# A change to a kernel

A Trainium2 kernel in Tile for eight cores. Each change is traced through the code before it is run; then its result is given, and at the end why.

## The inputs

From the reference program:

~~~python
kernel_name = 'mk_sandwich_d1_jaxref_r2_5a92f1'
~~~

The reference program's inputs, by name, type and shape, before any split over the cores:

~~~text
L0_attn_x: bfloat16 [2, 4096, 512]
L0_attn_W_qkvz: bfloat16 [512, 4096]
L0_attn_W_ba: bfloat16 [512, 16]
L0_attn_conv_w: bfloat16 [3072, 1, 4]
L0_attn_dt_bias: bfloat16 [8]
L0_attn_A_log: bfloat16 [8]
L0_attn_norm_weight: bfloat16 [128]
L0_attn_W_out: bfloat16 [1024, 512]
L0_ffn_weight: bfloat16 [512, 512]
L0_ffn_ln_gamma: bfloat16 [512]
L0_ffn_ln_beta: bfloat16 [512]
~~~

## The kernel

This version passes the check below.

~~~python
import concourse.bass as bass
import concourse.tile as tile
from concourse import mybir
BF = mybir.dt.bfloat16
F32 = mybir.dt.float32
ALU = mybir.AluOpType
ACTF = mybir.ActivationFunctionType
AX = mybir.AxisListType
PSUM = bass.MemoryType.PSUM
MESH = ("core_a", "core_b", "hbm")
GROUPS = [[0, 1, 2, 3, 4, 5, 6, 7]]
P = 128
NR = 8
LEVELS = (2, 4, 8, 16, 32, 64)
def input_shard_spec():
    return {
        "L0_attn_W_qkvz": (None, MESH),
        "L0_attn_W_ba": (None, MESH),
        "L0_attn_dt_bias": (MESH,),
        "L0_attn_A_log": (MESH,),
    }
def kernel(tc, ins, outs):
    nc = tc.nc
    ins = {k: v[tuple(slice(None) for _ in v.shape)] for k, v in ins.items()}
    x = ins["L0_attn_x"].flatten_outer_dims()
    out = outs[0]
    import contextlib
    with contextlib.ExitStack() as es:
        ep = lambda **k: es.enter_context(tc.tile_pool(**k))
        const = ep(name="const", bufs=1)
        big = ep(name="big", bufs=3)
        ln = ep(name="ln", bufs=2)
        un = ep(name="un", bufs=2)
        sc = ep(name="sc", bufs=2)
        po = ep(name="po", bufs=1)
        psA = ep(name="psA", bufs=3, space=PSUM)
        psP = ep(name="psP", bufs=1, space=PSUM)
        psI = ep(name="psI", bufs=2, space=PSUM)
        psS = ep(name="psS", bufs=2, space=PSUM)
        ident = const.tile([P, P], BF, name="ident")
        tri = const.tile([P, P], BF, name="tri")
        low = const.tile([P, P], BF, name="low")
        m1 = const.tile([P, P], BF, name="m1")
        ones = const.tile([P, P], BF, name="ones")
        onesf = const.tile([P, P], F32, name="onesf")
        nhalf = const.tile([P, 16], F32, name="nhalf")
        phalf = const.tile([P, 16], F32, name="phalf")
        nc.vector.memset(ones[:], 1.0)
        nc.vector.memset(onesf[:], 1.0)
        nc.vector.memset(nhalf[:], -0.5)
        nc.vector.memset(phalf[:], 0.5)
        nc.gpsimd.affine_select(ident[:], ones[:], pattern=[[1, P]], compare_op=ALU.is_equal, fill=0.0, base=0, channel_multiplier=-1)
        nc.gpsimd.affine_select(tri[:], ones[:], pattern=[[1, P]], compare_op=ALU.is_ge, fill=0.0, base=0, channel_multiplier=-1)
        nc.gpsimd.affine_select(low[:], ones[:], pattern=[[-1, P]], compare_op=ALU.is_gt, fill=0.0, base=0, channel_multiplier=1)
        nc.vector.memset(m1[:], -1.0)
        maskb = const.tile([P, P], BF, name="maskb")
        nc.gpsimd.memset(maskb[:], 0.0)
        nc.gpsimd.affine_select(maskb[:], maskb[:], pattern=[[1, P]], compare_op=ALU.is_ge, fill=-1e30, base=0, channel_multiplier=-1)
        m1v = m1[:].rearrange("p (n two) -> p n two", two=2)
        nc.gpsimd.affine_select(m1v, m1v, pattern=[[2, 64], [1, 2]], compare_op=ALU.is_equal, fill=0.0, base=-1, channel_multiplier=-1)
        nc.vector.memset(m1v[:, :, 0], 0.0)
        mask = {}
        for b in LEVELS:
            mk = const.tile([P, 64], BF, name=f"mask{b}")
            nc.vector.memset(mk[:], -1.0)
            v = mk[:].rearrange("p (n b) -> p n b", b=b)
            nc.gpsimd.affine_select(v, v, pattern=[[-2 * b, 64 // b], [0, b]], compare_op=ALU.is_ge, fill=0.0, base=-b, channel_multiplier=1)
            nc.gpsimd.affine_select(v, v, pattern=[[2 * b, 64 // b], [0, b]], compare_op=ALU.is_ge, fill=0.0, base=2 * b - 1, channel_multiplier=-1)
            mask[b] = mk
        pid = nc.sync.partition_id()
        row0 = pid * P + (pid // 4) * (4096 - 512)
        wq = const.tile([P, 4, 512], BF, name="wq")
        nc.scalar.dma_start(out=wq[:], in_=ins["L0_attn_W_qkvz"].rearrange("(k p) n -> p k n", p=P))
        wba = const.tile([P, 4, 2], BF, name="wba")
        nc.scalar.dma_start(out=wba[:], in_=ins["L0_attn_W_ba"].rearrange("(k p) n -> p k n", p=P))
        every = {}
        def gather(g):
            xo = ln.tile([P, 512], BF, name="xo")
            nc.sync.dma_start(out=xo[:], in_=x[bass.ds(row0 + g * 512, P), :])
            send = ln.tile([P, 4, P], BF, name="send")
            mv = ln.tile([P, 2], F32, name="mv")
            rs = ln.tile([P, 1], F32, name="rs")
            st = ln.tile([P, 6], F32, name="st")
            nc.vector.bn_stats(st[:], xo[:])
            nc.vector.bn_aggr(mv[:], st[:])
            nc.vector.tensor_scalar(rs[:], mv[:, 1:2], 1e-5, None, op0=ALU.add)
            nc.gpsimd.tensor_tensor(rs[:], rs[:], nhalf[:, :1], op=ALU.pow)
            xn = ln.tile([P, 512], BF, name="xn")
            nc.vector.tensor_scalar(xn[:], xo[:], mv[:, 0:1], rs[:, 0:1], op0=ALU.subtract, op1=ALU.mult)
            pt = psP.tile([P, 4, P], BF, name="pt", tag="p")
            for k in range(4):
                nc.tensor.transpose(pt[:, k, :], xn[:, k * P : (k + 1) * P], ident[:])
            nc.scalar.copy(send[:], pt[:])
            ev = big.tile([P, 8, 4, P], BF, name="every")
            sv = send[:].rearrange("p k t -> p (k t)")
            evv = ev[:].rearrange("p r k t -> p r (k t)")
            with tc.collective(replica_groups=GROUPS, shared_outs=[evv], sems=1, stream="ag") as cc:
                (recv,) = cc.sems
                inc = cc.remote_dma_broadcast_einops(evv, sv, remote_sem=recv, repeat="R p f -> S p R f")
                cc.wait_inc(recv, inc, acquire=[evv])
            every[g] = ev
        gather(0)
        gather(1)
        cwb = const.tile([P, 3, 4], BF, name="cwb")
        pid2 = nc.sync.partition_id()
        for s in range(3):
            nc.sync.dma_start(out=cwb[:, s, :], in_=ins["L0_attn_conv_w"][bass.ds(pid2 * P + s * 1024, P), 0, :])
        cwf = const.tile([P, 3, 4], F32, name="cwf")
        nc.vector.tensor_copy(cwf[:], cwb[:])
        diag = const.tile([P, 3, 4, P], BF, name="diag")
        for s in range(3):
            for j in range(4):
                nc.vector.tensor_scalar(diag[:, s, j, :], ident[:], cwf[:, s, j : j + 1], None, op0=ALU.mult)
        dtb = const.tile([P, 2], BF, name="dtb")
        nc.scalar.dma_start(out=dtb[:, 0:1], in_=ins["L0_attn_dt_bias"].unsqueeze(0).to_broadcast([P, 1]))
        nc.scalar.dma_start(out=dtb[:, 1:2], in_=ins["L0_attn_A_log"].unsqueeze(0).to_broadcast([P, 1]))
        dtf = const.tile([P, 2], F32, name="dtf")
        nc.vector.tensor_copy(dtf[:], dtb[:])
        nea = const.tile([P, 1], F32, name="nea")
        nc.scalar.activation(nea[:], dtf[:, 1:2], ACTF.Exp)
        nc.vector.tensor_scalar(nea[:], nea[:], -1.0, None, op0=ALU.mult)
        wo = const.tile([P, 8, 512], BF, name="wo")
        nc.scalar.dma_start(out=wo[:], in_=ins["L0_attn_W_out"].rearrange("(h p) n -> p h n", p=P))
        nwb = const.tile([P, 1], BF, name="nwb")
        nc.scalar.dma_start(out=nwb[:], in_=ins["L0_attn_norm_weight"].unsqueeze(1))
        nwf = const.tile([P, 1], F32, name="nwf")
        nc.vector.tensor_copy(nwf[:], nwb[:])
        wos = wo
        nc.vector.tensor_scalar(wos[:], wo[:], nwf[:], None, op0=ALU.mult)
        wf = po.tile([P, 4, 512], BF, name="wf", tag="eo", bufs=2)
        nc.scalar.dma_start(out=wf[:], in_=ins["L0_ffn_weight"].rearrange("(k p) n -> p k n", p=P))
        lgb = const.tile([P, 2, 512], BF, name="lgb")
        nc.scalar.dma_start(out=lgb[:, 0, :], in_=ins["L0_ffn_ln_gamma"].unsqueeze(0).to_broadcast([P, 512]))
        nc.scalar.dma_start(out=lgb[:, 1, :], in_=ins["L0_ffn_ln_beta"].unsqueeze(0).to_broadcast([P, 512]))
        wsum = const.tile([P, 1], F32, name="wsum")
        nc.vector.tensor_reduce(wsum[:], wf[:].rearrange("p k n -> p (k n)"), axis=AX.X, op=ALU.add, apply_absolute_value=True)
        pb = psA.tile([P, 1], F32, name="pb", tag="a")
        nc.tensor.matmul(pb[:], lhsT=onesf[:], rhs=wsum[:], start=True, stop=True)
        fbeta = const.tile([P, 1], F32, name="fbeta")
        nc.vector.tensor_scalar(fbeta[:], pb[:], 1.0 / (512 * 512), None, op0=ALU.mult)
        thr = const.tile([P, 2], F32, name="thr")
        nc.vector.tensor_scalar(thr[:, 0:1], fbeta[:], 1e-5, 0.5, op0=ALU.add, op1=ALU.mult)
        nc.vector.tensor_scalar(thr[:, 1:2], fbeta[:], 1e-5, -0.5, op0=ALU.add, op1=ALU.mult)
        fb128 = const.tile([P, 1], F32, name="fb128")
        nc.vector.tensor_scalar(fb128[:], fbeta[:], 1.0 / 128.0, None, op0=ALU.mult)
        wneg = const.tile([P, 4, 512], BF, name="wneg")
        wt = wneg
        nc.vector.tensor_scalar(wneg[:], wf[:], thr[:, 1:2], None, op0=ALU.is_lt)
        nc.vector.scalar_tensor_tensor(wt[:], wf[:], thr[:, 0:1], wneg[:], op0=ALU.is_gt, op1=ALU.subtract)
        Yb = [const.tile([P, 8, P], BF, name=f"Y{b}") for b in LEVELS]
        for t in Yb:
            nc.gpsimd.memset(t[:], 0.0)
        Sf = const.tile([P, 2, P], F32, name="Sf")
        nc.vector.memset(Sf[:], 0.0)
        Sb0 = sc.tile([P, 2, P], BF, name="Sb")
        nc.vector.memset(Sb0[:], 0.0)
        state = {"Sb": Sb0, "silu": None}
        def bc(ap, n=8):
            return ap.unsqueeze(2).to_broadcast([P, n, P])
        def b8(t):
            return t[:].unsqueeze(1).to_broadcast([P, 8, P])
        def scalars(g):
            ev = every[g]
            pba = psA.tile([P, 8, 2], F32, name="pba", tag="a")
            for r in range(8):
                for k in range(4):
                    nc.tensor.matmul(pba[:, r, :], lhsT=ev[:, r, k, :], rhs=wba[:, k, :], start=(k == 0), stop=(k == 3))
            xa = un.tile([P, 8], F32, name="xa")
            nc.vector.tensor_scalar(xa[:], pba[:, :, 1], dtf[:, 0:1], None, op0=ALU.add)
            ab = un.tile([P, 2, 8], F32, name="ab")
            nc.vector.scalar_tensor_tensor(ab[:, 0, :], xa[:], -1.0, xa[:], op0=ALU.mult, op1=ALU.max)
            nc.vector.tensor_copy(ab[:, 1, :], pba[:, :, 0])
            with contextlib.ExitStack() as st:
                if state["silu"] is not None:
                    st.enter_context(tc.issue_after(state["silu"].ins))
                pre_ = nc.scalar.preload_act_table_set("natural_log_exp_and_others")
            with tc.issue_after(pre_.ins):
                nc.scalar.activation(ab[:], ab[:], ACTF.Exp, scale=-1.0)
                lnv = un.tile([P, 8], F32, name="lnv")
                nc.scalar.activation(lnv[:], ab[:, 0, :], ACTF.Ln, bias=1.0)
                beta = un.tile([P, 8], F32, name="beta")
                nc.vector.tensor_scalar(beta[:], ab[:, 1, :], 1.0, None, op0=ALU.add)
                nc.vector.reciprocal(beta[:], beta[:])
                nc.vector.scalar_tensor_tensor(xa[:], xa[:], 0.0, lnv[:], op0=ALU.max, op1=ALU.add)
                gb = un.tile([P, 8], BF, name="gb")
                nc.vector.tensor_scalar(gb[:], xa[:], nea[:], None, op0=ALU.mult)
                pg = psA.tile([P, 3, 8], F32, name="pg", tag="a")
                for q, w in enumerate((tri, low, ones)):
                    nc.tensor.matmul(pg[:, q, :], lhsT=w[:], rhs=gb[:], start=True, stop=True)
                ng = un.tile([P, 8], F32, name="ng")
                nc.vector.tensor_scalar(ng[:], pg[:, 0, :], -1.0, None, op0=ALU.mult)
                eg = un.tile([P, 3, 8], F32, name="eg", bufs=4)
                nc.scalar.activation(eg[:], pg[:], ACTF.Exp)
                neG = un.tile([P, 8], F32, name="neG", bufs=4)
                nc.vector.tensor_scalar(neG[:], eg[:, 0, :], -1.0, None, op0=ALU.mult)
                D = un.tile([P, 8, P], BF, name="D")
                last = None
                for hh in range(2):
                    pd = psA.tile([P, 4, P], F32, name="pd", tag="a")
                    nc.tensor.matmul(pd[:], lhsT=ident[:], rhs=maskb[:].unsqueeze(1).to_broadcast([P, 4, P]), start=True, stop=False)
                    for t in range(4):
                        r = hh * 4 + t
                        nc.tensor.matmul(pd[:, t, :], lhsT=gb[:, r : r + 1].to_broadcast([P, P]), rhs=tri[:], start=False, stop=(t == 3))
                    for t in range(4):
                        r = hh * 4 + t
                        last = nc.scalar.activation(D[:, r, :], pd[:, t, :], ACTF.Exp, bias=ng[:, r : r + 1])
            return dict(beta=beta, D=D, eG=eg[:, 0, :], eR=eg[:, 1, :], eL=eg[:, 2, :], neG=neG[:], last=last)
        prevpj = [None, None]
        def proj(g, d, gate):
            ev = every[g]
            kq = un.tile([P, 8, 2, P], BF, name="kq", bufs=3)
            vT = un.tile([P, 8, P], BF, name="vT", bufs=1)
            zs = un.tile([P, 8, P], BF, name="zs", bufs=3)
            pjs = [un.tile([P, 3, 512], BF, name="pj", tag=f"pj{b}") for b in range(2)]
            for s in (1, 0, 2):
                for b in range(2):
                    r0 = b * 4
                    pj = pjs[b]
                    pp = psA.tile([P, 512], F32, name="pp", tag="a")
                    for k in range(4):
                        nc.tensor.matmul(pp[:], lhsT=wq[:, k, s * P : (s + 1) * P], rhs=ev[:, r0 : r0 + 4, k, :], start=(k == 0), stop=(k == 3))
                    nc.scalar.copy(pj[:, s, :], pp[:])
                for b in range(2):
                    r0 = b * 4
                    pj = pjs[b]
                    pc = psA.tile([P, 512], F32, name="pc", tag="a")
                    for j in (3, 2, 1, 0):
                        m = 3 - j
                        prev = prevpj[b]
                        fin = j == 0
                        nc.tensor.matmul(pc[:, m:512], lhsT=diag[:, s, j, :], rhs=pj[:, s, 0 : 512 - m], start=(j == 3), stop=(fin and prev is None))
                        if m and prev is not None:
                            nc.tensor.matmul(pc[:, 0:m], lhsT=diag[:, s, j, :], rhs=prev[:, s, 512 - m : 512], start=False, stop=fin)
                    dst = vT[:, r0 : r0 + 4, :] if s == 2 else kq[:, r0 : r0 + 4, 1 - s, :]
                    with tc.issue_after(gate.ins):
                        nc.scalar.activation(dst, pc[:].rearrange("p (t c) -> p t c", t=4), ACTF.Silu)
            for b in range(2):
                prevpj[b] = pjs[b]
                pz = psA.tile([P, 4, P], F32, name="pz", tag="a")
                for t in range(4):
                    for k in range(4):
                        nc.tensor.matmul(pz[:, t, :], lhsT=ev[:, b * 4 + t, k, :], rhs=wq[:, k, 384:512], start=(k == 0), stop=(k == 3))
                with tc.issue_after(gate.ins):
                    state["silu"] = nc.scalar.activation(zs[:, b * 4 : b * 4 + 4, :], pz[:], ACTF.Silu)
            sq = un.tile([P, 8, 2, P], BF, name="sq", bufs=1)
            nc.vector.tensor_tensor(sq[:], kq[:], kq[:], op=ALU.mult)
            pn = psA.tile([P, 2, 8], F32, name="pn", tag="a")
            for t in range(8):
                for s in range(2):
                    nc.tensor.matmul(pn[:, s, t : t + 1], lhsT=sq[:, t, s, :], rhs=ones[:, 0:1], start=True, stop=True)
            ke = un.tile([P, 8], F32, name="ke")
            qe = un.tile([P, 8], F32, name="qe", bufs=3)
            nc.vector.tensor_scalar(ke[:], pn[:, 0, :], 1e-6, None, op0=ALU.add)
            nc.vector.tensor_scalar(qe[:], pn[:, 1, :], 1e-6, 128e-6, op0=ALU.add, op1=ALU.mult)
            sk = un.tile([P, 8], F32, name="sk")
            nc.gpsimd.tensor_tensor(sk[:], ke[:], phalf[:, :8], op=ALU.pow)
            cc_ = un.tile([P, 8], F32, name="cc", bufs=3)
            nc.vector.reciprocal(cc_[:], ke[:])
            nc.vector.tensor_tensor(cc_[:], cc_[:], d["beta"][:], op=ALU.mult)
            kd = un.tile([P, 8, P], BF, name="kd", bufs=3)
            vs = un.tile([P, 8, P], BF, name="vs", bufs=3)
            ptk = psA.tile([P, 8, P], BF, name="ptk", tag="a")
            for t in range(8):
                nc.tensor.transpose(ptk[:, t, :], kq[:, t, 0, :], ident[:])
            for t in range(8):
                nc.scalar.activation(kd[:, t, :], ptk[:, t, :], ACTF.Copy, scale=d["eR"][:, t : t + 1])
            A = un.tile([P, 8, P], BF, name="A")
            at = un.tile([P, 8, P], BF, name="at", bufs=3)
            for hh in range(2):
                pk = psA.tile([P, 4, P], F32, name="pk", tag="a")
                for t in range(4):
                    r = hh * 4 + t
                    nc.tensor.matmul(pk[:, t, :], lhsT=kq[:, r, 0, :], rhs=kq[:, r, 0, :], start=True, stop=True)
                for t in range(4):
                    r = hh * 4 + t
                    nc.vector.scalar_tensor_tensor(A[:, r, :], pk[:, t, :], cc_[:, r : r + 1], d["D"][:, r, :], op0=ALU.mult, op1=ALU.mult)
                pq = psA.tile([P, 4, P], F32, name="pq", tag="a")
                for t in range(4):
                    r = hh * 4 + t
                    nc.tensor.matmul(pq[:, t, :], lhsT=kq[:, r, 0, :], rhs=kq[:, r, 1, :], start=True, stop=True)
                nc.vector.tensor_tensor(at[:, hh * 4 : hh * 4 + 4, :], pq[:], d["D"][:, hh * 4 : hh * 4 + 4, :], op=ALU.mult)
            U = un.tile([P, 8, P], BF, name="U", bufs=3)
            nc.vector.tensor_tensor(U[:], A[:], b8(m1), op=ALU.mult)
            nc.vector.tensor_tensor(U[:], U[:], b8(ident), op=ALU.add)
            ptv = psA.tile([P, 8, P], BF, name="ptv", tag="a")
            for t in range(8):
                nc.tensor.transpose(ptv[:, t, :], vT[:, t, :], ident[:])
            for t in range(8):
                nc.scalar.activation(vs[:, t, :], ptv[:, t, :], ACTF.Copy, scale=sk[:, t : t + 1])
            return dict(d, kq=kq, zs=zs, qe=qe, c=cc_, at=at, kd=kd, vs=vs, U=U, A=A)
        def invert(d):
            U, A = d["U"], d["A"]
            T = un.tile([P, 8, P], BF, name="T", bufs=1)
            ptt = psI.tile([P, 8, P], BF, name="ptt", tag="i")
            for t in range(8):
                nc.tensor.transpose(ptt[:, t, :], U[:, t, :], ident[:])
            nc.scalar.copy(T[:], ptt[:])
            for li, bs in enumerate(LEVELS):
                n = 64 // bs
                Y = Yb[li]
                half = lambda ap, o: ap.rearrange("p t (n two c) -> p t n two c", two=2, c=bs)[:, :, :, o, :]
                py = psI.tile([P, 8, n, bs], F32, name="py", tag="i")
                for t in range(8):
                    nc.tensor.matmul(py[:, t], lhsT=A[:, t, :], rhs=half(T[:], 0)[:, t], start=True, stop=True)
                if bs >= 32:
                    for i in range(n):
                        rows = slice((2 * i + 1) * bs, (2 * i + 2) * bs)
                        nc.scalar.mul(half(Y[:], 0)[rows, :, i, :], py[rows, :, i, :], -1.0)
                else:
                  nc.vector.tensor_tensor(half(Y[:], 0), py[:], mask[bs][:].rearrange("p (n c) -> p n c", c=bs).unsqueeze(1).to_broadcast([P, 8, n, bs]), op=ALU.mult)
                pu = psI.tile([P, 8, n, bs], F32, name="pu", tag="i")
                for t in range(8):
                    nc.tensor.matmul(pu[:, t], lhsT=Y[:, t, :], rhs=half(U[:], 1)[:, t], start=True, stop=True)
                if bs != 64:
                    pT = psI.tile([P, 8, n, bs], F32, name="pT", tag="i")
                    nc.tensor.matmul(pT[:], lhsT=ident[:], rhs=half(T[:], 0), start=True, stop=False)
                    for t in range(8):
                        nc.tensor.matmul(pT[:, t], lhsT=U[:, t, :], rhs=half(Y[:], 0)[:, t], start=False, stop=(t == 7))
                    nc.scalar.copy(half(T[:], 0), pT[:])
                if bs == 64:
                    nc.scalar.copy(U[0:64, :, 64:128], pu[0:64, :, 0, :])
                else:
                    nc.vector.tensor_tensor(half(U[:], 1), pu[:], half(U[:], 1), op=ALU.add)
        def scan(d):
            hs = po.tile([P, 8, P], BF, name="hs", bufs=2)
            o = un.tile([P, 8, P], BF, name="o", bufs=1)
            ov = o[:].rearrange("p (b t) c -> p b t c", b=2)
            ssq = un.tile([P, 8], F32, name="ssq")
            for t in range(4):
                Sb = state["Sb"]
                pw = psS.tile([P, 2, 2, P], F32, name="pw", tag="s")
                for b in range(2):
                    for s in range(2):
                        nc.tensor.matmul(pw[:, b, s, :], lhsT=d["kq"][:, b * 4 + t, s, :], rhs=Sb[:, b, :], start=True, stop=True)
                w = sc.tile([P, 2, P], BF, name="w")
                qs = sc.tile([P, 2, P], F32, name="qs")
                for b in range(2):
                    r = b * 4 + t
                    nc.vector.scalar_tensor_tensor(w[:, b, :], pw[:, b, 0, :], d["neG"][:, r : r + 1], d["vs"][:, r, :], op0=ALU.mult, op1=ALU.add)
                for b in range(2):
                    r = b * 4 + t
                    nc.scalar.activation(qs[:, b, :], pw[:, b, 1, :], ACTF.Copy, scale=d["eG"][:, r : r + 1])
                pv = psS.tile([P, 2, P], F32, name="pv", tag="s")
                for b in range(2):
                    nc.tensor.matmul(pv[:, b, :], lhsT=d["U"][:, b * 4 + t, :], rhs=w[:, b, :], start=True, stop=True)
                u = sc.tile([P, 2, P], BF, name="u")
                for b in range(2):
                    r = b * 4 + t
                    nc.scalar.activation(u[:, b, :], pv[:, b, :], ACTF.Copy, scale=d["c"][:, r : r + 1])
                pS = psS.tile([P, 2, 2, P], F32, name="pS", tag="s")
                for b in range(2):
                    nc.tensor.matmul(pS[:, b, 0, :], lhsT=d["kd"][:, b * 4 + t, :], rhs=u[:, b, :], start=True, stop=True)
                for b in range(2):
                    nc.tensor.matmul(pS[:, b, 1, :], lhsT=d["at"][:, b * 4 + t, :], rhs=u[:, b, :], start=True, stop=True)
                nb = sc.tile([P, 2, P], BF, name="Sb")
                for b in range(2):
                    r = b * 4 + t
                    nc.vector.scalar_tensor_tensor(nb[:, b, :], Sf[:, b, :], d["eL"][:, r : r + 1], pS[:, b, 0, :], op0=ALU.mult, op1=ALU.add)
                for b in range(2):
                    r = b * 4 + t
                    nc.vector.scalar_tensor_tensor(Sf[:, b, :], Sf[:, b, :], d["eL"][:, r : r + 1], pS[:, b, 0, :], op0=ALU.mult, op1=ALU.add)
                state["Sb"] = nb
                nc.vector.tensor_tensor(ov[:, :, t, :], pS[:, :, 1, :], qs[:], op=ALU.add)
                for b in range(2):
                    r = b * 4 + t
                    jk = sc.tile([P, P], BF, name="jk")
                    nc.scalar.activation(jk[:], o[:, r, :], ACTF.Square, accum_out=ssq[:, r : r + 1])
            s_ = un.tile([P, 8], F32, name="s_")
            nc.vector.scalar_tensor_tensor(s_[:], ssq[:], 1.0 / 128.0, d["qe"][:], op0=ALU.mult, op1=ALU.add)
            nc.gpsimd.tensor_tensor(s_[:], s_[:], nhalf[:, :8], op=ALU.pow)
            h = un.tile([P, 8, P], BF, name="h", bufs=1)
            for r in range(8):
                nc.vector.scalar_tensor_tensor(h[:, r, :], o[:, r, :], s_[:, r : r + 1], d["zs"][:, r, :], op0=ALU.mult, op1=ALU.mult)
            pth = psS.tile([P, 8, P], BF, name="pth", tag="s")
            for r in range(8):
                nc.tensor.transpose(pth[:, r, :], h[:, r, :], ident[:])
            nc.scalar.copy(hs[:], pth[:])
            return hs
        def exchange(hs):
            hr = po.tile([P, 8, P], BF, name="hr", bufs=2)
            with tc.collective(replica_groups=GROUPS, shared_outs=[hr[:]], sems=1, stream="a2a") as cc:
                (recv,) = cc.sems
                inc = cc.remote_dma_broadcast_einops(hr[:], hs[:], remote_sem=recv, rearrange="R p S f -> S p R f")
                cc.wait_inc(recv, inc, acquire=[hr[:]])
            return hr
        def post(g, hr):
            pa = psP.tile([P, 512], F32, name="pa", tag="p")
            for r in range(8):
                nc.tensor.matmul(pa[:], lhsT=hr[:, r, :], rhs=wos[:, r, :], start=(r == 0), stop=(r == 7))
            st = po.tile([P, 6], F32, name="fst")
            mv = po.tile([P, 3, 2], F32, name="fmv")
            rr = po.tile([P, 8], F32, name="frr")
            nc.vector.bn_stats(st[:], pa[:])
            nc.vector.bn_aggr(mv[:, 0, :], st[:])
            nc.vector.tensor_scalar(rr[:, 0:1], mv[:, 0, 1:2], 1e-5, None, op0=ALU.add)
            nc.gpsimd.tensor_tensor(rr[:, 0:1], rr[:, 0:1], nhalf[:, 0:1], op=ALU.pow)
            x1 = po.tile([P, 512], F32, name="x1")
            xr = po.tile([P, 512], BF, name="xr")
            nc.sync.dma_start(out=xr[:], in_=x[bass.ds(row0 + g * 512, P), :])
            nc.vector.scalar_tensor_tensor(x1[:], pa[:], rr[:, 0:1], xr[:], op0=ALU.mult, op1=ALU.add)
            nc.vector.tensor_tensor(rr[:, 6:7], mv[:, 0, 0:1], rr[:, 0:1], op=ALU.mult)
            st2 = po.tile([P, 6], F32, name="fst2")
            nc.vector.bn_stats(st2[:], x1[:])
            nc.vector.bn_aggr(mv[:, 1, :], st2[:])
            nc.vector.tensor_scalar(rr[:, 1:2], mv[:, 1, 1:2], 1.0 + 1e-3, 1e-8, op0=ALU.mult, op1=ALU.add)
            nc.gpsimd.tensor_tensor(rr[:, 1:2], rr[:, 1:2], nhalf[:, 0:1], op=ALU.pow)
            xn = po.tile([P, 512], F32, name="fxn")
            nc.vector.scalar_tensor_tensor(xn[:], x1[:], mv[:, 1, 0:1], lgb[:, 0, :], op0=ALU.subtract, op1=ALU.mult)
            nc.vector.scalar_tensor_tensor(xn[:], xn[:], rr[:, 1:2], lgb[:, 1, :], op0=ALU.mult, op1=ALU.add)
            nc.vector.tensor_reduce(rr[:, 2:3], xn[:], axis=AX.X, op=ALU.max, apply_absolute_value=True)
            nc.vector.reciprocal(rr[:, 3:4], rr[:, 2:3])
            nc.vector.tensor_scalar(rr[:, 3:4], rr[:, 3:4], 128.0, None, op0=ALU.mult)
            nc.vector.tensor_scalar(rr[:, 4:5], rr[:, 2:3], fb128[:], None, op0=ALU.mult)
            xq = po.tile([P, 512], BF, name="xq")
            nc.vector.tensor_scalar(xn[:], xn[:], rr[:, 3:4], 128.0 - 1e-5, op0=ALU.mult, op1=ALU.min)
            nc.vector.tensor_scalar(xq[:], xn[:], -128.0 + 1e-5, None, op0=ALU.max)
            ptx = psP.tile([P, 4, P], BF, name="ptx", tag="p")
            for k in range(4):
                nc.tensor.transpose(ptx[:, k, :], xq[:, k * P : (k + 1) * P], ident[:])
            xt = po.tile([P, 4, P], BF, name="xt")
            nc.scalar.copy(xt[:], ptx[:])
            py = psP.tile([P, 512], F32, name="pyf", tag="p")
            for k in range(4):
                nc.tensor.matmul(py[:], lhsT=xt[:, k, :], rhs=wt[:, k, :], start=(k == 0), stop=(k == 3))
            st3 = po.tile([P, 6], F32, name="fst3")
            nc.vector.bn_stats(st3[:], py[:])
            nc.vector.bn_aggr(mv[:, 2, :], st3[:])
            nc.vector.tensor_tensor(rr[:, 5:6], rr[:, 4:5], rr[:, 4:5], op=ALU.mult)
            nc.vector.tensor_scalar(rr[:, 5:6], rr[:, 5:6], mv[:, 2, 1:2], 1e-5, op0=ALU.mult, op1=ALU.add)
            nc.gpsimd.tensor_tensor(rr[:, 5:6], rr[:, 5:6], nhalf[:, 0:1], op=ALU.pow)
            nc.vector.tensor_tensor(rr[:, 5:6], rr[:, 5:6], rr[:, 4:5], op=ALU.mult)
            yo = po.tile([P, 512], F32, name="yo", tag="fxn")
            nc.vector.scalar_tensor_tensor(rr[:, 7:8], mv[:, 2, 0:1], rr[:, 5:6], rr[:, 6:7], op0=ALU.mult, op1=ALU.add)
            nc.vector.tensor_scalar(rr[:, 7:8], rr[:, 7:8], -1.0, None, op0=ALU.mult)
            nc.scalar.activation(yo[:], py[:], ACTF.Identity, bias=rr[:, 7:8], scale=rr[:, 5:6])
            ob = po.tile([P, 512], BF, name="ob")
            nc.vector.tensor_tensor(ob[:], yo[:], x1[:], op=ALU.add)
            eo = po.tile([P, 8, 512], BF, name="eo", bufs=2)
            with tc.collective(replica_groups=GROUPS, shared_outs=[eo[:]], sems=1, stream="out") as cc:
                (recv,) = cc.sems
                inc = cc.remote_dma_broadcast_einops(eo[:], ob[:], remote_sem=recv, repeat="R p f -> S p R f")
                cc.wait_inc(recv, inc, acquire=[eo[:]])
            for b in range(2):
                nc.sync.dma_start(out=out[b, g * 512 : (g + 1) * 512, :].rearrange("(r p) c -> p r c", p=P), in_=eo[:, b * 4 : b * 4 + 4, :])
        data = {}
        hsend = {}
        pre = {0: scalars(0)}
        for step in range(NR + 3):
            if 2 <= step + 2 < NR:
                gather(step + 2)
            if step >= 3:
                post(step - 3, hsend.pop(step - 3))
            if 2 <= step < NR + 2:
                hs = scan(data.pop(step - 2))
                hsend[step - 2] = exchange(hs)
            if step + 1 < NR:
                d1 = scalars(step + 1)
            if 1 <= step <= NR:
                invert(data[step - 1])
            if step < NR:
                data[step] = proj(step, pre.pop(step), d1["last"])
            if step + 1 < NR:
                pre[step + 1] = d1
~~~

## The check

Each version is built for the chip and then run in the instruction-level simulator with its race detector on. The run must end, and the outputs must be finite and agree with the reference within bounds. A version can fail by a data race, a semaphore race, a deadlock, NaN or inf, wrong values, a read of memory that it has not written, or a refusal by the build. The simulator fills memory that was never written with NaN and refuses most reads of bytes that still belong to an earlier tile. Tile gives a tile its slot at its first write; tiles of one tag take their slots in the order in which the code first writes them, while other ready work may be reordered; a deadlock over slots is found when the kernel is built.

## Change 1, to the kernel above

~~~diff
--- before.py
+++ after.py
@@ -33,10 +33,12 @@
         un = ep(name="un", bufs=2)
         sc = ep(name="sc", bufs=2)
         po = ep(name="po", bufs=1)
-        psA = ep(name="psA", bufs=3, space=PSUM)
+        psA = ep(name="psA", bufs=2, space=PSUM)
+        psC = ep(name="psC", bufs=1, space=PSUM)
         psP = ep(name="psP", bufs=1, space=PSUM)
         psI = ep(name="psI", bufs=2, space=PSUM)
-        psS = ep(name="psS", bufs=2, space=PSUM)
+        psS = ep(name="psS", bufs=1, space=PSUM)
+        psO = ep(name="psO", bufs=1, space=PSUM)
         ident = const.tile([P, P], BF, name="ident")
         tri = const.tile([P, P], BF, name="tri")
         low = const.tile([P, P], BF, name="low")
@@ -161,7 +163,7 @@
             return t[:].unsqueeze(1).to_broadcast([P, 8, P])
         def scalars(g):
             ev = every[g]
-            pba = psA.tile([P, 8, 2], F32, name="pba", tag="a")
+            pba = psC.tile([P, 8, 2], F32, name="pba", tag="c")
             for r in range(8):
                 for k in range(4):
                     nc.tensor.matmul(pba[:, r, :], lhsT=ev[:, r, k, :], rhs=wba[:, k, :], start=(k == 0), stop=(k == 3))
@@ -184,7 +186,7 @@
                 nc.vector.scalar_tensor_tensor(xa[:], xa[:], 0.0, lnv[:], op0=ALU.max, op1=ALU.add)
                 gb = un.tile([P, 8], BF, name="gb")
                 nc.vector.tensor_scalar(gb[:], xa[:], nea[:], None, op0=ALU.mult)
-                pg = psA.tile([P, 3, 8], F32, name="pg", tag="a")
+                pg = psC.tile([P, 3, 8], F32, name="pg", tag="c")
                 for q, w in enumerate((tri, low, ones)):
                     nc.tensor.matmul(pg[:, q, :], lhsT=w[:], rhs=gb[:], start=True, stop=True)
                 ng = un.tile([P, 8], F32, name="ng")
@@ -194,21 +196,23 @@
                 neG = un.tile([P, 8], F32, name="neG", bufs=4)
                 nc.vector.tensor_scalar(neG[:], eg[:, 0, :], -1.0, None, op0=ALU.mult)
                 D = un.tile([P, 8, P], BF, name="D")
+                EG = un.tile([P, 8, P], BF, name="EG")
                 last = None
                 for hh in range(2):
-                    pd = psA.tile([P, 4, P], F32, name="pd", tag="a")
-                    nc.tensor.matmul(pd[:], lhsT=ident[:], rhs=maskb[:].unsqueeze(1).to_broadcast([P, 4, P]), start=True, stop=False)
+                    pd = psC.tile([P, 4, P], F32, name="pd", tag="c")
                     for t in range(4):
                         r = hh * 4 + t
-                        nc.tensor.matmul(pd[:, t, :], lhsT=gb[:, r : r + 1].to_broadcast([P, P]), rhs=tri[:], start=False, stop=(t == 3))
+                        nc.tensor.matmul(pd[:, t, :], lhsT=gb[:, r : r + 1].to_broadcast([P, P]), rhs=tri[:], start=True, stop=True)
+                    nc.scalar.activation(EG[:, hh * 4 : hh * 4 + 4, :], pd[:], ACTF.Exp)
+                    nc.tensor.matmul(pd[:], lhsT=ident[:], rhs=maskb[:].unsqueeze(1).to_broadcast([P, 4, P]), start=False, stop=True, skip_group_check=True)
                     for t in range(4):
                         r = hh * 4 + t
                         last = nc.scalar.activation(D[:, r, :], pd[:, t, :], ACTF.Exp, bias=ng[:, r : r + 1])
-            return dict(beta=beta, D=D, eG=eg[:, 0, :], eR=eg[:, 1, :], eL=eg[:, 2, :], neG=neG[:], last=last)
+            return dict(beta=beta, D=D, EG=EG, eG=eg[:, 0, :], eR=eg[:, 1, :], eL=eg[:, 2, :], neG=neG[:], last=last)
         prevpj = [None, None]
         def proj(g, d, gate):
             ev = every[g]
-            kq = un.tile([P, 8, 2, P], BF, name="kq", bufs=3)
+            kq = un.tile([P, 8, 2, P], BF, name="kq")
             vT = un.tile([P, 8, P], BF, name="vT", bufs=1)
             zs = un.tile([P, 8, P], BF, name="zs", bufs=3)
             pjs = [un.tile([P, 3, 512], BF, name="pj", tag=f"pj{b}") for b in range(2)]
@@ -242,52 +246,60 @@
                         nc.tensor.matmul(pz[:, t, :], lhsT=ev[:, b * 4 + t, k, :], rhs=wq[:, k, 384:512], start=(k == 0), stop=(k == 3))
                 with tc.issue_after(gate.ins):
                     state["silu"] = nc.scalar.activation(zs[:, b * 4 : b * 4 + 4, :], pz[:], ACTF.Silu)
-            sq = un.tile([P, 8, 2, P], BF, name="sq", bufs=1)
-            nc.vector.tensor_tensor(sq[:], kq[:], kq[:], op=ALU.mult)
-            pn = psA.tile([P, 2, 8], F32, name="pn", tag="a")
-            for t in range(8):
-                for s in range(2):
-                    nc.tensor.matmul(pn[:, s, t : t + 1], lhsT=sq[:, t, s, :], rhs=ones[:, 0:1], start=True, stop=True)
-            ke = un.tile([P, 8], F32, name="ke")
-            qe = un.tile([P, 8], F32, name="qe", bufs=3)
-            nc.vector.tensor_scalar(ke[:], pn[:, 0, :], 1e-6, None, op0=ALU.add)
-            nc.vector.tensor_scalar(qe[:], pn[:, 1, :], 1e-6, 128e-6, op0=ALU.add, op1=ALU.mult)
-            sk = un.tile([P, 8], F32, name="sk")
-            nc.gpsimd.tensor_tensor(sk[:], ke[:], phalf[:, :8], op=ALU.pow)
-            cc_ = un.tile([P, 8], F32, name="cc", bufs=3)
-            nc.vector.reciprocal(cc_[:], ke[:])
-            nc.vector.tensor_tensor(cc_[:], cc_[:], d["beta"][:], op=ALU.mult)
+            D = d["D"]
+            sq = un.tile([P, 2, 8, P], BF, name="sq", bufs=1)
+            nn = []
+            for s in range(2):
+                nc.vector.tensor_tensor(sq[:, s], kq[:, :, s, :], kq[:, :, s, :], op=ALU.mult)
+                pn = psA.tile([P, 8], F32, name="pn", tag="a")
+                for t in range(8):
+                    nc.tensor.matmul(pn[:, t : t + 1], lhsT=sq[:, s, t, :], rhs=ones[:, 0:1], start=True, stop=True)
+                e = un.tile([P, 8], F32, name=("ke", "qe")[s], bufs=3)
+                if s == 0:
+                    nc.vector.tensor_scalar(e[:], pn[:], 1e-6, None, op0=ALU.add)
+                    cc_ = un.tile([P, 8], F32, name="cc")
+                    nc.vector.reciprocal(cc_[:], e[:])
+                    nc.vector.tensor_tensor(cc_[:], cc_[:], d["beta"][:], op=ALU.mult)
+                    ec = un.tile([P, 8], F32, name="ec")
+                    nc.vector.tensor_tensor(ec[:], cc_[:], d["eR"], op=ALU.mult)
+                    sk = un.tile([P, 8], F32, name="sk")
+                    nc.gpsimd.tensor_tensor(sk[:], e[:], phalf[:, :8], op=ALU.pow)
+                    for r in range(8):
+                        nc.vector.tensor_scalar(D[:, r, :], D[:, r, :], cc_[:, r : r + 1], None, op0=ALU.mult)
+                else:
+                    nc.vector.tensor_scalar(e[:], pn[:], 1e-6, 128e-6, op0=ALU.add, op1=ALU.mult)
+                    qe = e
+            kt = un.tile([P, 8, P], BF, name="kt")
             kd = un.tile([P, 8, P], BF, name="kd", bufs=3)
             vs = un.tile([P, 8, P], BF, name="vs", bufs=3)
             ptk = psA.tile([P, 8, P], BF, name="ptk", tag="a")
             for t in range(8):
                 nc.tensor.transpose(ptk[:, t, :], kq[:, t, 0, :], ident[:])
-            for t in range(8):
-                nc.scalar.activation(kd[:, t, :], ptk[:, t, :], ACTF.Copy, scale=d["eR"][:, t : t + 1])
+            nc.scalar.copy(kt[:], ptk[:])
             A = un.tile([P, 8, P], BF, name="A")
             at = un.tile([P, 8, P], BF, name="at", bufs=3)
-            for hh in range(2):
-                pk = psA.tile([P, 4, P], F32, name="pk", tag="a")
-                for t in range(4):
-                    r = hh * 4 + t
-                    nc.tensor.matmul(pk[:, t, :], lhsT=kq[:, r, 0, :], rhs=kq[:, r, 0, :], start=True, stop=True)
-                for t in range(4):
-                    r = hh * 4 + t
-                    nc.vector.scalar_tensor_tensor(A[:, r, :], pk[:, t, :], cc_[:, r : r + 1], d["D"][:, r, :], op0=ALU.mult, op1=ALU.mult)
-                pq = psA.tile([P, 4, P], F32, name="pq", tag="a")
-                for t in range(4):
-                    r = hh * 4 + t
-                    nc.tensor.matmul(pq[:, t, :], lhsT=kq[:, r, 0, :], rhs=kq[:, r, 1, :], start=True, stop=True)
-                nc.vector.tensor_tensor(at[:, hh * 4 : hh * 4 + 4, :], pq[:], d["D"][:, hh * 4 : hh * 4 + 4, :], op=ALU.mult)
             U = un.tile([P, 8, P], BF, name="U", bufs=3)
-            nc.vector.tensor_tensor(U[:], A[:], b8(m1), op=ALU.mult)
-            nc.vector.tensor_tensor(U[:], U[:], b8(ident), op=ALU.add)
+            for s, dst in ((0, A), (1, at)):
+                for hh in range(2):
+                    sl = slice(hh * 4, hh * 4 + 4)
+                    pk = psA.tile([P, 4, P], F32, name="pk", tag="a")
+                    for t in range(4):
+                        r = hh * 4 + t
+                        nc.tensor.matmul(pk[:, t, :], lhsT=kq[:, r, 0, :], rhs=kq[:, r, s, :], start=True, stop=True)
+                    nc.vector.tensor_tensor(dst[:, sl, :], pk[:], D[:, sl, :], op=ALU.mult)
+                if s == 0:
+                    nc.vector.tensor_tensor(U[:], A[:], b8(m1), op=ALU.mult)
+                    nc.vector.tensor_tensor(U[:], U[:], b8(ident), op=ALU.add)
+            qg = un.tile([P, 8, P], BF, name="qg", bufs=3)
+            nc.vector.tensor_tensor(qg[:], kq[:, :, 1, :], d["EG"][:], op=ALU.mult)
+            for t in range(8):
+                nc.vector.tensor_scalar(kd[:, t, :], kt[:, t, :], ec[:, t : t + 1], None, op0=ALU.mult)
             ptv = psA.tile([P, 8, P], BF, name="ptv", tag="a")
             for t in range(8):
                 nc.tensor.transpose(ptv[:, t, :], vT[:, t, :], ident[:])
             for t in range(8):
                 nc.scalar.activation(vs[:, t, :], ptv[:, t, :], ACTF.Copy, scale=sk[:, t : t + 1])
-            return dict(d, kq=kq, zs=zs, qe=qe, c=cc_, at=at, kd=kd, vs=vs, U=U, A=A)
+            return dict(d, zs=zs, qe=qe, at=at, kd=kd, vs=vs, U=U, A=A, kt=kt, qg=qg)
         def invert(d):
             U, A = d["U"], d["A"]
             T = un.tile([P, 8, P], BF, name="T", bufs=1)
@@ -321,60 +333,65 @@
                     nc.scalar.copy(U[0:64, :, 64:128], pu[0:64, :, 0, :])
                 else:
                     nc.vector.tensor_tensor(half(U[:], 1), pu[:], half(U[:], 1), op=ALU.add)
+            U2 = un.tile([P, 8, P], BF, name="U2", bufs=1)
+            kc = un.tile([P, 8, P], BF, name="kc")
+            for t in range(8):
+                nc.vector.tensor_scalar(U2[:, t, :], U[:, t, :], d["neG"][:, t : t + 1], None, op0=ALU.mult)
+            for hh in range(2):
+                pkc = psI.tile([P, 4, P], F32, name="pkc", tag="i")
+                for t in range(4):
+                    r = hh * 4 + t
+                    nc.tensor.matmul(pkc[:, t, :], lhsT=d["kt"][:, r, :], rhs=U2[:, r, :], start=True, stop=True)
+                nc.scalar.copy(kc[:, hh * 4 : hh * 4 + 4, :], pkc[:])
+            d["kc"] = kc
         def scan(d):
             hs = po.tile([P, 8, P], BF, name="hs", bufs=2)
-            o = un.tile([P, 8, P], BF, name="o", bufs=1)
-            ov = o[:].rearrange("p (b t) c -> p b t c", b=2)
+            h = un.tile([P, 8, P], BF, name="h", bufs=1)
+            hv = h[:].rearrange("p (b t) c -> p t b c", b=2)
+            zv = d["zs"][:].rearrange("p (b t) c -> p t b c", b=2)
             ssq = un.tile([P, 8], F32, name="ssq")
             for t in range(4):
                 Sb = state["Sb"]
-                pw = psS.tile([P, 2, 2, P], F32, name="pw", tag="s")
-                for b in range(2):
-                    for s in range(2):
-                        nc.tensor.matmul(pw[:, b, s, :], lhsT=d["kq"][:, b * 4 + t, s, :], rhs=Sb[:, b, :], start=True, stop=True)
-                w = sc.tile([P, 2, P], BF, name="w")
-                qs = sc.tile([P, 2, P], F32, name="qs")
+                W = psS.tile([P, 2, 2, P], F32, name="W", tag="s")
+                for b in range(2):
+                    nc.tensor.matmul(W[:, 0, b, :], lhsT=d["U"][:, b * 4 + t, :], rhs=d["vs"][:, b * 4 + t, :], start=True, stop=False)
+                    nc.tensor.matmul(W[:, 0, b, :], lhsT=d["kc"][:, b * 4 + t, :], rhs=Sb[:, b, :], start=False, stop=True)
+                y = sc.tile([P, 2, P], BF, name="y")
+                nc.scalar.copy(y[:], W[:, 0])
+                for b in range(2):
+                    nc.tensor.matmul(W[:, 1, b, :], lhsT=d["kd"][:, b * 4 + t, :], rhs=y[:, b, :], start=True, stop=True)
+                nb = sc.tile([P, 2, P], BF, name="Sb")
                 for b in range(2):
                     r = b * 4 + t
-                    nc.vector.scalar_tensor_tensor(w[:, b, :], pw[:, b, 0, :], d["neG"][:, r : r + 1], d["vs"][:, r, :], op0=ALU.mult, op1=ALU.add)
+                    nc.vector.scalar_tensor_tensor(nb[:, b, :], Sf[:, b, :], d["eL"][:, r : r + 1], W[:, 1, b, :], op0=ALU.mult, op1=ALU.add)
                 for b in range(2):
                     r = b * 4 + t
-                    nc.scalar.activation(qs[:, b, :], pw[:, b, 1, :], ACTF.Copy, scale=d["eG"][:, r : r + 1])
-                pv = psS.tile([P, 2, P], F32, name="pv", tag="s")
-                for b in range(2):
-                    nc.tensor.matmul(pv[:, b, :], lhsT=d["U"][:, b * 4 + t, :], rhs=w[:, b, :], start=True, stop=True)
-                u = sc.tile([P, 2, P], BF, name="u")
-                for b in range(2):
-                    r = b * 4 + t
-                    nc.scalar.activation(u[:, b, :], pv[:, b, :], ACTF.Copy, scale=d["c"][:, r : r + 1])
-                pS = psS.tile([P, 2, 2, P], F32, name="pS", tag="s")
-                for b in range(2):
-                    nc.tensor.matmul(pS[:, b, 0, :], lhsT=d["kd"][:, b * 4 + t, :], rhs=u[:, b, :], start=True, stop=True)
-                for b in range(2):
-                    nc.tensor.matmul(pS[:, b, 1, :], lhsT=d["at"][:, b * 4 + t, :], rhs=u[:, b, :], start=True, stop=True)
-                nb = sc.tile([P, 2, P], BF, name="Sb")
-                for b in range(2):
-                    r = b * 4 + t
-                    nc.vector.scalar_tensor_tensor(nb[:, b, :], Sf[:, b, :], d["eL"][:, r : r + 1], pS[:, b, 0, :], op0=ALU.mult, op1=ALU.add)
-                for b in range(2):
-                    r = b * 4 + t
-                    nc.vector.scalar_tensor_tensor(Sf[:, b, :], Sf[:, b, :], d["eL"][:, r : r + 1], pS[:, b, 0, :], op0=ALU.mult, op1=ALU.add)
+                    nc.vector.scalar_tensor_tensor(Sf[:, b, :], Sf[:, b, :], d["eL"][:, r : r + 1], W[:, 1, b, :], op0=ALU.mult, op1=ALU.add)
                 state["Sb"] = nb
-                nc.vector.tensor_tensor(ov[:, :, t, :], pS[:, :, 1, :], qs[:], op=ALU.add)
-                for b in range(2):
-                    r = b * 4 + t
-                    jk = sc.tile([P, P], BF, name="jk")
-                    nc.scalar.activation(jk[:], o[:, r, :], ACTF.Square, accum_out=ssq[:, r : r + 1])
+                t2 = t % 2
+                if t2 == 0:
+                    O = psO.tile([P, 2, 2, P], F32, name="O", tag="o")
+                for b in range(2):
+                    nc.tensor.matmul(O[:, t2, b, :], lhsT=d["qg"][:, b * 4 + t, :], rhs=Sb[:, b, :], start=True, stop=False)
+                    nc.tensor.matmul(O[:, t2, b, :], lhsT=d["at"][:, b * 4 + t, :], rhs=y[:, b, :], start=False, stop=True)
+                if t2 == 1:
+                    for tt in (t - 1, t):
+                        for b in range(2):
+                            r = b * 4 + tt
+                            jk = sc.tile([P, P], BF, name="jk")
+                            nc.scalar.activation(jk[:], O[:, tt % 2, b, :], ACTF.Square, accum_out=ssq[:, r : r + 1])
+                    nc.vector.tensor_tensor(hv[:, t - 1 : t + 1], O[:], zv[:, t - 1 : t + 1], op=ALU.mult)
             s_ = un.tile([P, 8], F32, name="s_")
             nc.vector.scalar_tensor_tensor(s_[:], ssq[:], 1.0 / 128.0, d["qe"][:], op0=ALU.mult, op1=ALU.add)
             nc.gpsimd.tensor_tensor(s_[:], s_[:], nhalf[:, :8], op=ALU.pow)
-            h = un.tile([P, 8, P], BF, name="h", bufs=1)
+            ds_ = un.tile([P, 8, P], BF, name="ds_", bufs=1)
             for r in range(8):
-                nc.vector.scalar_tensor_tensor(h[:, r, :], o[:, r, :], s_[:, r : r + 1], d["zs"][:, r, :], op0=ALU.mult, op1=ALU.mult)
-            pth = psS.tile([P, 8, P], BF, name="pth", tag="s")
-            for r in range(8):
-                nc.tensor.transpose(pth[:, r, :], h[:, r, :], ident[:])
-            nc.scalar.copy(hs[:], pth[:])
+                nc.vector.tensor_scalar(ds_[:, r, :], ident[:], s_[:, r : r + 1], None, op0=ALU.mult)
+            for b in range(2):
+                pth = psO.tile([P, 4, P], F32, name="pth", tag="o")
+                for t in range(4):
+                    nc.tensor.matmul(pth[:, t, :], lhsT=h[:, b * 4 + t, :], rhs=ds_[:, b * 4 + t, :], start=True, stop=True)
+                nc.scalar.copy(hs[:, b * 4 : b * 4 + 4, :], pth[:])
             return hs
         def exchange(hs):
             hr = po.tile([P, 8, P], BF, name="hr", bufs=2)
~~~

### Trace

1. The diff, in order.
   - Pools: psA 3→2, new psC 1, psS 2→1, new psO 1.
   - `scalars`: `pba`, `pg` and `pd` move to psC tag "c". New SBUF tile `EG`. The `pd` group is reordered: four `start=True` matmuls, a read into `EG`, then the mask matmul with `start=False, skip_group_check=True`.
   - `proj`: `kq` goes to 2 slots and norms are computed per s. `cc_` is folded into `D` in place. New tiles are `ec`, `kt` and `qg`; `kd` comes from `kt`.
   - `invert`: new `U2`, `pkc` and `kc`.
   - `scan`: one PSUM tile `W` per t, an `O` tile per two t, `y`, `h` formed from `O` and `zs`, and `ds_` as a diagonal for the final transposing matmul.

2. PSUM count. 2+1+1+2+1+1 = 8 banks. `W` is 2·2·128·4 = 2048 bytes; `O`, `pd` and `pth` are each 2048. All fit one bank.

3. SBUF growth. Added: `EG` 4, `kt` 4, `qg` 6, `U2` 2, `kc` 4, `ds_` 2, `y` 1 = 23 KiB. Removed: one `kq` slot 4, `o` 2, `w` 1, `qs` 2, `u` 1 = 10 KiB. The pools then hold about const 37, big 24, ln 6.5, un 90, sc 2.5, po 32, near 192 KiB plus small tiles. That is over 5 KiB below the roughly 208 KiB usable, so space does not refuse the build.

4. Do slots in psC deadlock? For g=0: `pba` is read by `xa` and `ab`, then `pg` is written, read by `ng` and `eg`, then `pd` for hh=0, then hh=1. No producer of a later tile is needed to release an earlier one. The table preload waits on the preceding proj's silu, whose PSUM is in psA. No cycle is visible.

5. The `pd` bank, hh=0, by hand. `nc.tensor.matmul(pd[:, t, :], ..., start=True, stop=True)` runs for t=0..3, each writing 128 fp32 columns on 128 partitions. The Trainium skill's PSUM page states that a first matmul clears the written-bits of the whole 2 KiB bank over the quadrants it writes, leaving the data, then sets its own columns.
   - After t=0: bits set on columns 0–127.
   - After t=1: only 128–255 set.
   - After t=2: only 256–383 set.
   - After t=3: only 384–511 set. All data still hold G_c.

6. Is `EG` right? `nc.scalar.activation(EG[:, hh * 4 : hh * 4 + 4, :], pd[:], ACTF.Exp)` reads data, not bits, so it gets exp(G_c) for all four t. This read is sound.

7. Does the mask add onto G? `nc.tensor.matmul(pd[:], lhsT=ident[:], rhs=maskb..., start=False, stop=True, skip_group_check=True)` covers 512 columns. A matmul without the first flag adds where the bit is set and overwrites where it is clear. Columns 384–511 become G_c + mask; columns 0–383 become mask alone. The intervening ScalarE read changes no bit. The version before put the mask first with the one `start=True`, and the per-t matmuls accumulated. That protection is gone, and the skipped check leaves nothing in the printed lines to restore it.

8. What reaches `D`? With `bias=ng[:, r : r + 1]`, ng = −G_s. For t=3: exp(G_c − G_s) on c ≥ s, at most 1. For t=0,1,2: exp(−G_s) on c ≥ s, and 0 elsewhere. G_s is a running sum of g, where `gb` is softplus times `nea`, and `nea` = −exp(A_log) is negative. So −G_s is positive and grows with s. With softplus near 0.69 and A near 1, s=127 gives about 88, near the fp32 exponent limit; a larger A exceeds it. This happens for r=0,1,2 and 4,5,6, in every g, on every core.

9. Is it damped later? `D[:, r, :]` is scaled by `cc_`, then multiplied into `A` and `at`. `invert` builds the inverse of a unit triangular matrix from `A`: entries are sums over chains of products, so factors exp(−G_s) multiply level by level from bs=2 to 64. Growth that was bounded by 1 becomes products of many large numbers, so fp32 overflow and inf − inf are likely. The state `Sf` carries it on to later t, and `post` normalises with `bn_stats`, which does not remove a NaN. If A_log is strongly negative, the result stays finite and merely wrong; input magnitudes are not printed.

10. Remaining formulas. `kc`[d,c] = Σ_s k[s,d]·U[s,c]·neG_s, and `W[:, 0]` = Uᵀvs + kcᵀSb, matching the former Uᵀ(neG·kS + vs). The factor c moves into `D` rows (`at`) and `ec` (`kd`), where u formerly carried it. `qg` = q·EG replaces the eG scale. `h` times diag(s_) yields the scaled transpose. All agree.

11. Could groups in `W` and `O` suffer the step 5 fault? For b=0 the pair start/accumulate is written before b=1's `start=True`. In code order each sum closes before the next clear. Whether the scheduler may hoist b=1's first matmul over b=0's second is not shown; no fault is taken from that.

12. Reuse. `kt` and `kc` have 2 slots: `invert(step-1)` reads `kt` before `proj(step)` is traced; `kc` of step−2 is read by `scan` before `invert(step-1)` writes the other. `y` is written before `W[:, 1]` is produced, and Tile's bank tracking orders ScalarE against TensorE. `W[:, 1]`'s clear comes after both `W[:, 0]` sums, and only data are read from them. No stale read appears.

13. Weighing. The cleared bits in `pd` act on every schedule: three of four tiles lose G in the exponent. Since exp(−G_s) is unbounded above and the triangular inverse compounds it, inf or NaN is expected along the way; finite wrong values are the lesser alternative. A bank conflict or slot deadlock has no supporting line.

Verdict before the run: it produces NaN or inf (chance of passing: 6 in 100).

### Result

The version produced NaN or inf.

~~~text
concourse.bass_interp.WorkerFailure: Worker process crashed during simulation: 1 (exit code 1), 2 (exit code 1), 3 (exit code 1), 4 (exit code 1), 5 (exit code 1), 6 (exit code 1), 7 (exit code 1), 8 (exit code 1)
Worker 1 raised bass_rust.NonfiniteError: dt.float32@pd_361_set:[[512, 128], [1, 128]]_acted has 4371 nonfinite elements, 26.678466796875%
(The other workers' errors are in this exception's `raised`, and on stderr.)
~~~

## Trying a fix

Steps 5, 7 and 8 found it. The message's `[[512, 128], [1, 128]]` is one `pd[:, t, :]` slice; 4371 of its 16384 values, 26.68%, are nonfinite at the `ACTF.Exp` activation. The repair must leave the written-bits set on all 512 columns before the mask matmul.

~~~diff
--- before.py
+++ after.py
@@ -201,7 +201,8 @@
                 for hh in range(2):
                     pd = psC.tile([P, 4, P], F32, name="pd", tag="c")
+                    nc.tensor.matmul(pd[:], lhsT=low[:, 127:128].to_broadcast([P, P]), rhs=ones[:].unsqueeze(1).to_broadcast([P, 4, P]), start=True, stop=False)
                     for t in range(4):
                         r = hh * 4 + t
-                        nc.tensor.matmul(pd[:, t, :], lhsT=gb[:, r : r + 1].to_broadcast([P, P]), rhs=tri[:], start=True, stop=True)
+                        nc.tensor.matmul(pd[:, t, :], lhsT=gb[:, r : r + 1].to_broadcast([P, P]), rhs=tri[:], start=False, stop=(t == 3))
                     nc.scalar.activation(EG[:, hh * 4 : hh * 4 + 4, :], pd[:], ACTF.Exp)
                     nc.tensor.matmul(pd[:], lhsT=ident[:], rhs=maskb[:].unsqueeze(1).to_broadcast([P, 4, P]), start=False, stop=True, skip_group_check=True)
~~~

Column 127 of `low` is all zero, so the opener writes zeros over 512 columns and sets every bit; the four matmuls add G, `EG` reads it, and the mask adds onto it. The opener and its group follow the form that passed before, with no new tile. Remaining risks are rounding from the bf16 products in `D`, `qg` and `kc`, and the order of the open sums in `W` and `O`, where b=1 clears bits. Neither outweighs the cure. Chance of passing: 85 in 100.

The patched version passed the check.

The run confirms that the opener cures the fault: all 512 columns of `pd` keep their bits when the mask is added, and the outputs agree within bounds. The patched version was not run on a chip. It gives up no part of the change, only one extra full-bank matmul of zeros for each half. The passing run includes the open sums in `W` and `O`, but tested neither alone, and the code shows no other place that must be mended.

## Why change 1 failed

The Trainium skill's PSUM page decides the case. A first matmul clears the written-bits of the whole 2 KiB bank over the quadrants it writes, and a later matmul without that flag adds only where a bit is set. The kernel before the change was protected by a single `start=True`, on a mask matmul that covered the whole bank.

On a chip (not run), the page's measured trn2 rule gives the same infinities, and with no error raised.

The trace in hindsight. The forecast before the first run was right, and steps 5, 7 and 8 decided it.

Step 8's estimate assumed an unprinted A. The count of nonfinite elements, 4371 = 93·94/2, is that of the c ≥ s triangle for the 93 rows s = 35 to 127. Overflow therefore likely begins at s = 35, at about 2.5 per position on average. The slice is one of t = 0, 1 and 2; no offset is printed to say which.

Step 9 looked for overflow in `invert`, also on unprinted magnitudes. The message places it earlier, in the `D` activation itself, and so closes step 9's alternative of a finite result for these inputs.

Step 11's question about `W` and `O` was not reached by the failing run. The patched version passed with those lines unchanged, so they did no visible harm there.

To carry over. When a change lets a later `start=False` matmul add onto several column slices of one PSUM bank, replay the written-bits after each `start=True`. In the quadrants they share, only columns written by the last of them or after it still accumulate, though the data of all slices remain readable.
